# A change to a kernel

A Trainium2 kernel in Tile for eight cores. Each change is traced through the code before it is run; then its result is given, and at the end why.

## The inputs

From the reference program:

~~~python
kernel_name = 'mk_conv_preact_d2_conv_nhwc384_r2_4deea0'
~~~

The reference program's inputs, by name, type and shape, before any split over the cores:

~~~text
x: bfloat16 [16, 56, 56, 192]
L0_conv_W_attn: bfloat16 [192, 54]
L0_conv_b_attn: bfloat16 [54]
L0_conv_W_v: bfloat16 [192, 192]
L0_conv_b_v: bfloat16 [192]
L0_conv_W_proj: bfloat16 [192, 192]
L0_conv_b_proj: bfloat16 [192]
L1_conv_qkv_weight: bfloat16 [576, 192]
L1_conv_qkv_bias: bfloat16 [576]
L1_conv_proj_weight: bfloat16 [192, 192]
L1_conv_proj_bias: bfloat16 [192]
L1_conv_rel_pos_bias_table: bfloat16 [169, 12]
~~~

## The kernel

This version passes the check below. Parts that the changes do not touch are left out, as marked.

~~~python
import numpy as np
import ml_dtypes
import concourse.tile as tile
from concourse import mybir
from concourse.libnrt import ArmIdentity
from concourse.replica_groups import get_dma_mask_from_physical
BF = mybir.dt.bfloat16
F32 = mybir.dt.float32
ACTF = mybir.ActivationFunctionType
ALU = mybir.AluOpType
AX = mybir.AxisListType
ET = mybir.EngineType
NEG = -30000.0
LEAD = 16
_PHYS = {ArmIdentity(k, n=128).logical: ArmIdentity(k, n=128).pa for k in range(128)}
def input_shard_spec():
    return {"x": (("core_a", "core_b", "hbm"), None, None, None)}
def _const_arrays():
    c = {}
    c["ident"] = np.eye(128, dtype=np.float32)
    L = np.zeros((128, 3, 121), np.float32)
    for g in range(2):
        for ky in range(11):
            for kx in range(11):
                k = ky * 11 + kx
                for hh in range(3):
                    L[64 * g + hh * 9 + (ky % 3) * 3 + kx % 3, hh, k] = 1.0
                    for q in range(9):
                        if abs(ky - 1 - q) > 1:
                            L[64 * g + 32 + q, hh, k] = NEG
                        if abs(kx - 1 - q) > 1:
                            L[64 * g + 41 + q, hh, k] = NEG
    c["L"] = L.reshape(128, 363)
    A = np.zeros((128, 9, 2, 32), np.float32)
    A4 = np.zeros((128, 2, 2, 32), np.float32)
    for sy in range(3):
        for sx in range(3):
            for Y in range(6):
                for X in range(19):
                    A[Y * 19 + X, sy * 3 + sx, :, 3 * (Y % 3) + sy] = 1.0
                    A[Y * 19 + X, sy * 3 + sx, :, 9 + 3 * (X % 3) + sx] = 1.0
                    if Y == 0 and sy < 2:
                        A4[32 * sx + X, sy, :, sy] = 1.0
                        A4[32 * sx + X, sy, :, 9 + 3 * (X % 3) + sx] = 1.0
    c["A"] = A.reshape(128, 9 * 64)
    c["A4"] = A4.reshape(128, 128)
    E0 = np.zeros((85, 128), np.float32)
    for ky in range(7):
        for kx in range(7):
            i = (6 - ky) * 13 + 6 - kx
            for w in range(2):
                E0[i, 64 * w + ky * 7 + kx] = 1.0
    c["E0"] = E0
    def reg(r, last):
        return 0 if not last else (1 if r < 4 else 2)
    M = np.zeros((128, 4, 49), np.float32)
    for var in range(4):
# ... lines 58 to 64 left out
                        M[64 * w + k, var, q] = -100.0
    c["M"] = M.reshape(128, 4 * 49)
    O = np.zeros((128, 2, 32), np.float32)
    for e in range(2):
        O[:, e, 16 * e:16 * e + 16] = 1.0
    c["O"] = O.reshape(128, 64)
    ind = np.zeros((1, 58, 58), np.float32)
    ind[:, 1:57, 1:57] = 1.0
    c["ind"] = ind.reshape(1, 58 * 58)
    b = {k: v.astype(ml_dtypes.bfloat16) for k, v in c.items()}
    f = {}
    G = np.zeros((96, 96), np.float32)
    for i in range(96):
        G[i, i // 6 * 6:i // 6 * 6 + 6] = 1.0 / 6
    f["G"] = G
    qm = np.zeros((128, 2), np.float32)
    for p in range(128):
        qm[p, (p // 16) % 2] = 0.25
    f["qm"] = qm
    return b, f
def kernel(tc, ins, outs):
    nc = tc.nc
    out = outs[0]
    of = out[:, :, :, :].flatten()
    bconst, fconst = _const_arrays()
    stag = nc.dram_tensor("stag", [8, 2, 8, 98, 768], BF)
    from contextlib import ExitStack
    es = ExitStack()
    with es:
        cp = es.enter_context(tc.sbuf_pool(name="const", bufs=1))
        wk = es.enter_context(tc.sbuf_pool(name="work", bufs=2))
        sm = es.enter_context(tc.sbuf_pool(name="small", bufs=2))
        big = es.enter_context(tc.sbuf_pool(name="big", bufs=2))
        pp = es.enter_context(tc.psum_pool(name="ps", bufs=2))
        cur = [0]
        SHARE = {"P0": ("P", 2, 3024), "P1": ("P", 2, 3024), "vS": ("vS", 2, 1344), "lz1": ("vS", 2, 1344), "qA": ("ex", 1, 972), "qB": ("sh", 1, 972),
                 "R": ("R", 2, 1008), "O": ("R", 2, 1008), "xh": ("xh", 2, 1694), "Vz": ("xh", 2, 1694), "sh": ("sh", 1, 972), "ex": ("ex", 1, 972),
                 "junk": ("vS", 2, 1344), "wqr": ("P", 2, 3024), "bsb": ("P", 2, 3024), "wpr": ("vS", 2, 1344), "tsh": ("vS", 2, 1344)}
        def wt(shape, dt, name, b=None):
            import math
            b = cur[0] if b is None else b
            if name not in SHARE:
                return wk.tile(shape, dt, name=name, tag=f"{name}_{b}", bufs=1)
            tag, bufs, cols = SHARE[name]
            t = wk.tile([128, cols], BF, name=name, tag=f"{tag}_{b}", bufs=bufs)
            n = math.prod(shape[1:])
            v = t[0:shape[0], 0:n * (2 if dt == F32 else 1)]
            if dt == F32:
                v = v.bitcast(F32)
            if len(shape) > 2:
                names = "abcdefg"[:len(shape) - 1]
                v = v.rearrange(f"p ({' '.join(names)}) -> p {' '.join(names)}", **{names[i]: shape[i + 1] for i in range(len(names))})
            return v
        def smt(shape, dt, name):
            return sm.tile(shape, dt, name=name, tag=f"{name}_{cur[0]}", bufs=1)
        def psum(name):
            return pp.tile([128, 2, 512], F32, name=name, tag="psA", bufs=2)
        def psb(name):
            return pp.tile([128, 512], F32, name=name, tag="psB", bufs=4)
        nc.scalar.preload_act_table_set("natural_log_exp_and_others")
        xin = []
        for b in range(2):
            t = big.tile([128, 6272], BF, name=f"xin{b}", tag="big")
            v = t[0:112, 0:5376].rearrange("p (j c) -> p j c", j=28)
            xf = ins["x"][b].flatten().rearrange("(p j c) -> p j c", p=112, j=28)
            for j0 in range(0, 28, 7):
                nc.sync.dma_start(out=v[:, j0:j0 + 7], in_=xf[:, j0:j0 + 7])
            xin.append(v)
        warm = cp.tile([128, 512], BF, name="warm")
        nc.vector.memset(warm[:], 0.5)
        wps = psum("wps")
        for k in range(24):
            nc.tensor.matmul(wps[:, k % 2, :], lhsT=warm[:, 0:128], rhs=warm[:], start=True, stop=True)
        C = {}
        def load_const(k, eng):
            v, dt = (bconst[k], BF) if k in bconst else (fconst[k], F32)
            d = nc.inline_tensor(v, name="c_" + k)
            C[k] = cp.tile(list(v.shape), dt, name="k_" + k)
            eng.dma_start(out=C[k][:], in_=d[:, :])
        load_const("ident", nc.scalar)
        ident = C["ident"]
        dind = nc.inline_tensor(bconst["ind"], name="c_ind")
        xT = []
        for b in range(2):
            t = cp.tile([128, 2, 58, 58], BF, name=f"xT{b}")
            nc.gpsimd.memset(t[96:128].bitcast(F32), 0.0)
            nc.vector.memset(t[0:96, :, 0:58:57, :], 0.0)
            nc.vector.memset(t[0:96, :, :, 0:58:57], 0.0)
            nc.scalar.dma_start(out=t[96:97, 1].rearrange("p a b -> p (a b)"), in_=dind[:, :])
            xT.append(t)
        load_const("G", nc.scalar)
        wv = cp.tile([97, 2, 192], BF, name="wv")
        wa = cp.tile([97, 2, 54], BF, name="wa")
        nc.scalar.dma_start(out=wv[0:96], in_=ins["L0_conv_W_v"][:, :].rearrange("(c p) n -> p c n", c=2))
        nc.scalar.dma_start(out=wv[96:97, 1], in_=ins["L0_conv_b_v"][None, :])
        nc.scalar.dma_start(out=wa[0:96], in_=ins["L0_conv_W_attn"][:, :].rearrange("(c p) n -> p c n", c=2))
        nc.scalar.dma_start(out=wa[96:97, 1], in_=ins["L0_conv_b_attn"][None, :])
        wp0 = cp.tile([128, 2, 192], BF, name="wp0")
        nc.gpsimd.memset(wp0[96:128], 0.0)
        nc.scalar.dma_start(out=wp0[0:96], in_=ins["L0_conv_W_proj"][:, :].rearrange("(c p) n -> p c n", c=2))
        nc.scalar.dma_start(out=wp0[96:97, 1], in_=ins["L0_conv_b_proj"][None, :])
        for k in ("A", "A4", "L"):
            load_const(k, nc.scalar)
        for k in ("E0", "M", "O", "qm"):
            load_const(k, nc.sync)
        wqr = wt([96, 6, 192], BF, name="wqr", b=1)
        nc.sync.dma_start(out=wqr[:], in_=ins["L1_conv_qkv_weight"][:, :].rearrange("(a p) n -> p a n", a=6))
        wpr = wt([96, 2, 192], BF, name="wpr", b=1)
        nc.sync.dma_start(out=wpr[:], in_=ins["L1_conv_proj_weight"][:, :].rearrange("(a p) n -> p a n", a=2))
        qb_r = cp.tile([128, 6], BF, name="qb_r")
        qb = ins["L1_conv_qkv_bias"]
        nc.sync.dma_start(out=qb_r[:, 0:1], in_=qb[0:128].rearrange("(p a) -> p a", a=1))
        nc.sync.dma_start(out=qb_r[0:64, 1:2], in_=qb[128:192].rearrange("(p a) -> p a", a=1))
        nc.sync.dma_start(out=qb_r[0:96, 2:4], in_=qb[384:576].rearrange("(c p) -> p c", c=2))
        tb = ins["L1_conv_rel_pos_bias_table"]
        tsh = wt([85, 7, 84], BF, name="tsh", b=1)
        tab = tb[:, :].flatten()
        nc.sync.dma_start(out=tsh[:], in_=_overlap(tab, [[12, 85], [156, 7], [1, 84]]))
        wext = cp.tile([97, 2, 6, 5, 5], BF, name="wext")
        for c in range(2):
            P = 96 + c
            src = wa[0:P, c, :].rearrange("p (h i j) -> p h i j", h=6, i=3)
            for (i0, ni, si) in ((0, 3, 0), (3, 2, 0)):
                for (j0, nj, sj) in ((0, 3, 0), (3, 2, 0)):
                    for i in range(ni):
                        nc.gpsimd.tensor_copy(wext[0:P, c, :, i0 + i, j0:j0 + nj], src[:, :, si + i, sj:sj + nj])
        wqT = cp.tile([96, 2, 576], BF, name="wqT")
        wp1 = cp.tile([97, 2, 192], BF, name="wp1")
        bpr = cp.tile([97, 192], BF, name="bpr")
        Bt = cp.tile([128, 4, 6, 98], BF, name="Bt")
        qbf = cp.tile([128, 6], F32, name="qbf")
        nc.sync.dma_start(out=bpr[96:97, :], in_=ins["L1_conv_proj_bias"][None, :])
        def setup1():
            nc.vector.memset(qb_r[64:128, 1:2], 0.0)
            nc.vector.tensor_copy(qbf[:, 0:2], qb_r[:, 0:2])
            nc.vector.tensor_copy(qbf[0:96, 2:4], qb_r[0:96, 2:4])
            for a in range(6):
                for c in range(2):
                    tp = psb("tp")
                    tv = tp[0:96, 0:48].bitcast(BF)
                    nc.tensor.transpose(tv, wqr[:, a, 96 * c:96 * c + 96], ident[0:96, 0:96])
                    if a == 0:
                        pieces = [(0, 96, 0)]
                    elif a == 1:
                        pieces = [(0, 32, 96), (32, 64, 128)]
                    elif a == 2:
                        pieces = [(0, 96, 256)]
                    elif a == 3:
                        pieces = [(0, 32, 352), (32, 64, 192)]
                    if a < 4:
                        for (s0, n, d0) in pieces:
                            nc.vector.tensor_copy(wqT[:, c, d0:d0 + n], tv[:, s0:s0 + n])
                    else:
                        p0 = (a - 4) * 3
                        src = tv.rearrange("p (q e d) -> p e q d", q=3, e=2)
                        for e in range(2):
                            d0 = 384 + e * 96 + p0 * 16
                            nc.vector.tensor_copy(wqT[:, c, d0:d0 + 48].rearrange("p (q d) -> p q d", q=3), src[:, e])
            for a in range(2):
                for c in range(2):
                    tp = psb("tp")
                    tv = tp[0:96, 0:48].bitcast(BF)
                    nc.tensor.transpose(tv, wpr[:, a, 96 * c:96 * c + 96], ident[0:96, 0:96])
                    nc.vector.tensor_copy(wp1[0:96, c, 96 * a:96 * a + 96], tv)
            bps = psum("bps")
            for h2 in range(2):
                lo, n = (0, 4) if h2 == 0 else (4, 3)
                nc.tensor.matmul(bps[:, h2, 0:n * 84], lhsT=C["E0"][:], rhs=tsh[:, lo:lo + n, :].rearrange("p a b -> p (a b)"), start=True, stop=True)
            bsb = wt([128, 49, 12], F32, name="bsb", b=1)
            nc.vector.tensor_copy(bsb[:, 0:28, :].rearrange("p a b -> p (a b)"), bps[:, 0, 0:336])
            nc.vector.tensor_copy(bsb[:, 28:49, :].rearrange("p a b -> p (a b)"), bps[:, 1, 0:252])
            for var in range(4):
                nc.vector.tensor_tensor(
                    out=Bt[:, var].rearrange("p s (e q) -> p (s e) q", e=2),
                    in0=bsb[:].rearrange("p q h -> p h q"),
                    in1=C["M"][:, None, var * 49:var * 49 + 49].to_broadcast([128, 12, 49]),
                    op=ALU.add)
        x1T = [None, None]
        At = []
        for k in range(4):
            n = 9 if k % 2 == 0 else 2
            t = cp.tile([128, n, 2, 64], BF, name=f"At{k}")
            nc.vector.memset(t[:, :, :, 0:32], 0.0)
            nc.gpsimd.tensor_copy(t[:, :, :, 32:64], (C["A"] if n == 9 else C["A4"])[:].rearrange("p (a g c) -> p a g c", a=n, g=2))
            At.append(t)
        YT = []
        for k in range(2):
            t = cp.tile([128, 2, 504], BF, name=f"yT{k}")
            nc.gpsimd.memset(t[96:128].bitcast(F32), 0.0)
            nc.vector.memset(t[96:97, 1], 1.0)
            YT.append(t)
        XW = []
        for k in range(4):
            t = cp.tile([128, 2, 8, 64], BF, name=f"xw{k}")
            nc.gpsimd.memset(t[:].bitcast(F32), 0.0)
            XW.append(t)
        NUT = 4
        UT = []
        for k in range(NUT):
            t = cp.tile([128, 2, 7, 56], BF, name=f"UT{k}")
            nc.gpsimd.memset(t[96:128].bitcast(F32), 0.0)
            nc.vector.memset(t[96:97], 1.0)
            UT.append(t)
        stts = [None, None]
        eps = cp.tile([96, 1], F32, name="eps")
        nc.vector.memset(eps[:], 1e-5)
        def group_stats(st, tag):
            g = psb("gps")
            nc.tensor.matmul(g[0:96, 0:4], lhsT=C["G"][:], rhs=st[:].rearrange("p c k -> p (c k)"), start=True, stop=True)
            ge = smt([96, 2, 2], F32, name="ge")
            nc.vector.tensor_copy(ge[:].rearrange("p c k -> p (c k)"), g[0:96, 0:4])
            msq = smt([96, 2], F32, name="msq")
            nc.vector.tensor_tensor(out=msq[:], in0=ge[:, :, 0], in1=ge[:, :, 0], op=ALU.mult)
            var = smt([96, 2], F32, name="var")
            nc.vector.tensor_tensor(out=var[:], in0=ge[:, :, 1], in1=msq[:], op=ALU.subtract)
            nc.vector.tensor_scalar(var[:], var[:], 0.0, None, op0=ALU.max)
            lnv = smt([96, 2], F32, name="lnv")
            nc.scalar.activation(lnv[:], var[:], ACTF.Ln, bias=eps[:], scale=1.0)
            r = smt([96, 2], F32, name="r")
            nc.scalar.activation(r[:], lnv[:], ACTF.Exp, scale=-0.5)
            nm = smt([96, 2], BF, name="nm")
            nc.vector.tensor_scalar(nm[:], ge[:, :, 0], -1.0, None, op0=ALU.mult)
            return r, nm
        def l0(b):
            X = xin[b]
            T = xT[b]
            sums = smt([96, 2, 2, 4], F32, name="sums")
            for j0 in range(0, 28, 7):
                views = []
                for c in range(2):
                    tp = psb("xtp")
                    tv = tp[0:96, 0:392].bitcast(BF).rearrange("p (j q) -> p j q", j=7)
                    for j in range(7):
                        nc.tensor.transpose(tv[:, j, :], X[:, j0 + j, 96 * c:96 * c + 96], ident[0:112, 0:112])
                    src = tv.rearrange("p j (r h) -> p r h j", h=2)
                    dst = T[0:96, c, 1:57, 1:57].rearrange("p r (h j) -> p r h j", h=2)[:, :, :, j0:j0 + 7]
                    views.append((tv, src, dst))
                for c, what in ((0, 0), (1, 1), (1, 0), (0, 1)):
                    tv, src, dst = views[c]
                    if what == 0:
                        nc.vector.tensor_scalar(dst, src, 1.0, 0.0, op0=ALU.mult, op1=ALU.add, accum_out=sums[:, c, 0, j0 // 7:j0 // 7 + 1])
                    else:
                        junk = wt([96, 784], BF, name="junk")
                        nc.scalar.activation(junk[:].rearrange("p (j q) -> p j q", j=7), tv, ACTF.Square, accum_out=sums[:, c, 1, j0 // 7:j0 // 7 + 1])
                yield
            st = smt([96, 2, 2], F32, name="st")
            nc.vector.tensor_reduce(out=st[:].rearrange("p c k -> p (c k)"), in_=sums[:].rearrange("p c k s -> p (c k) s"), axis=AX.X, op=ALU.add)
            nc.vector.tensor_scalar(st[:], st[:], 1.0 / 3136, None, op0=ALU.mult)
            r, nm = group_stats(st, "a")
            wvf = wt([128, 2, 192], BF, name="wvf")
            wef = wt([128, 2, 6, 5, 5], BF, name="wef")
            nc.vector.memset(wvf[96:128], 0.0)
# ... lines 317 to 330 left out
            x1T[b] = big.tile([128, 6272], BF, name=f"x1T{b}", tag="big")[:].rearrange("p (c a b) -> p c a b", c=2, a=56)
            Rq = {}
            def logits(q):
                A_ps = psb("A")
                small = q == 3
                NY = 1 if small else 6
# ... lines 337 to 344 left out
                PR = 96 if small else 114
                F = ns * 54
                if small:
                    for sx in range(3):
                        for sy in range(2):
                            a, bb = (-sy) % 3, (-sx) % 3
                            for c in range(2):
                                P = 128
                                nc.tensor.matmul(A_ps[32 * sx:32 * sx + 32, 54 * sy:54 * sy + 54], lhsT=xs[0:P, c, sy, sx, 0:32], rhs=wef[0:P, c, :, a:a + 3, bb:bb + 3], start=(c == 0), stop=(c == 1))
                else:
                    for sy in range(3):
                        for sx in range(3):
                            s = sy * 3 + sx
                            a, bb = (-sy) % 3, (-sx) % 3
                            for c in range(2):
                                P = 128
                                nc.tensor.matmul(A_ps[0:114, 54 * s:54 * s + 54], lhsT=xs[0:P, c, sy, sx, :], rhs=wef[0:P, c, :, a:a + 3, bb:bb + 3], start=(c == 0), stop=(c == 1))
                v9 = A_ps[0:PR, 0:F].rearrange("p (g r) -> p g r", r=9)
                mx = wt([128, 54], F32, name="mx")
                nc.vector.tensor_reduce(out=mx[0:PR, 0:F // 9], in_=v9, axis=AX.X, op=ALU.max)
                sh = wt([128, 54, 9], F32, name="sh")
                shv = sh[0:PR, 0:F // 9]
                nc.vector.tensor_tensor(out=shv, in0=v9, in1=mx[0:PR, 0:F // 9, None].to_broadcast([PR, F // 9, 9]), op=ALU.subtract)
                ex = wt([128, 54, 9], F32, name="ex")
                nc.scalar.activation(ex[0:PR, 0:F // 9], shv, ACTF.Exp)
                zs = wt([128, 54], F32, name="zs")
                nc.vector.tensor_reduce(out=zs[0:PR, 0:F // 9], in_=ex[0:PR, 0:F // 9], axis=AX.X, op=ALU.add)
                lz = wt([128, 54], F32, name="lz")
                nc.scalar.activation(lz[0:PR, 0:F // 9], zs[0:PR, 0:F // 9], ACTF.Ln)
                at = At[(1 if small else 0) + 2 * b]
                for g in range(2):
                    nc.vector.tensor_tensor(
                        out=at[0:PR, :, g, 0:27].rearrange("p s (h r) -> p s h r", h=3),
                        in0=shv.rearrange("p (s g h) r -> p g s h r", s=ns, g=2)[:, g],
                        in1=lz[0:PR, 0:F // 9].rearrange("p (s g h) -> p g s h", s=ns, g=2)[:, g, :, :, None].to_broadcast([PR, ns, 3, 9]),
                        op=ALU.subtract)
                yield
                R = wt([128, 2, 9, 56], BF, name="R")
                Rq[q] = R
                if small:
                    R_ps = psb("R")
                    rv = R_ps[:, 0:112].rearrange("p (y x) -> p y x", y=2)
                    for sx in range(3):
                        NX = 19 if sx < 2 else 18
                        for sy in range(2):
                            nc.tensor.matmul(rv[:, sy, sx:56:3], lhsT=at[0:96, sy].rearrange("p a b -> p (a b)"), rhs=ident[0:96, 32 * sx:32 * sx + NX], start=True, stop=True)
                    nc.vector.tensor_copy(R[:, 0, 0:2, :].rearrange("p a b -> p (a b)"), R_ps[:, 0:112])
                else:
                    for t in range(2):
                        R_ps = psb("R")
                        rv = R_ps[:, 0:504].rearrange("p (y x) -> p y x", y=9)
                        iv = ident[0:114, 57 * t:57 * t + 57].rearrange("p (y x) -> p y x", y=3)
                        for sy in range(3):
                            for sx in range(3):
                                NX = 19 if sx < 2 else 18
                                nc.tensor.matmul(rv[:, sy:9:3, sx:56:3], lhsT=at[0:114, sy * 3 + sx].rearrange("p a b -> p (a b)"), rhs=iv[:, :, 0:NX], start=True, stop=True)
                        (nc.vector.tensor_copy if t == 0 else nc.scalar.copy)(R[:, t].rearrange("p a b -> p (a b)"), R_ps[:, 0:504])
                        if t == 0:
                            yield
            PV = {}
            def stA(ty):
                R = Rq[ty // 2]
                ny = 9 if ty < 6 else 2
                N = ny * 56
                y0 = 9 * ty
                xh = wt([128, 2, 7, 11, 11], BF, name="xh")
                nc.gpsimd.memset(xh[:, :, 6, :, 4:11], 0.0)
                nr = 11 if ty < 6 else 4
                if ty == 6:
                    nc.gpsimd.memset(xh[:, :, :, 4:11, :], 0.0)
                for c in range(2):
                    P = 128
                    rows_ = T[0:P, c, y0:y0 + nr, :]
                    ho = xh[0:P, c, :, 0:nr]
                    nc.gpsimd.tensor_copy(ho[:, 0:6, :, 0:9].rearrange("p x a b -> p a x b"), rows_[:, :, 0:54].rearrange("p a (x b) -> p a x b", x=6))
                    nc.gpsimd.tensor_copy(ho[:, 0:5, :, 9:11].rearrange("p x a b -> p a x b"), rows_[:, :, 9:54].rearrange("p a (x b) -> p a x b", x=5)[:, :, :, 0:2])
                    nc.gpsimd.tensor_copy(ho[:, 5, :, 9:11], rows_[:, :, 54:56])
                    nc.gpsimd.tensor_copy(ho[:, 6, :, 0:4], rows_[:, :, 54:58])
                P0 = wt([121, 3, 2, 504], BF, name="P0")
                for hh in range(3):
                    S = psum("S0")
                    for g in range(2):
                        nc.tensor.matmul(S[0:121, g, 0:N], lhsT=C["L"][64 * g:64 * g + 64, hh * 121:hh * 121 + 121], rhs=R[64 * g:64 * g + 64, ty % 2, 0:ny].rearrange("p a b -> p (a b)"), start=True, stop=True)
                    nc.scalar.activation(P0[:, hh, :, 0:N], S[0:121, :, 0:N], ACTF.Exp)
                    yield
                vS = wt([121, 7, 192], BF, name="vS")
                for x0 in range(0, 7, 2):
                    nx = min(2, 7 - x0)
                    V = psb("V0")
                    for x in range(nx):
                        for c in range(2):
                            nc.tensor.matmul(V[0:121, 192 * x:192 * x + 192], lhsT=xh[:, c, x0 + x].rearrange("p a b -> p (a b)"), rhs=wvf[:, c], start=(c == 0), stop=(c == 1))
                    (nc.vector.tensor_copy if x0 in (0, 4) else nc.scalar.copy)(vS[:, x0:x0 + nx].rearrange("p b n -> p (b n)"), V[0:121, 0:192 * nx])
                    if x0 < 6:
                        yield
                PV[ty] = (P0, vS)
                yield
            def stB(ty):
                ny = 9 if ty < 6 else 2
                N = ny * 56
                y0 = 9 * ty
                P0, vS = PV.pop(ty)
                yT = YT[b]
                for g in range(2):
                    Y = psb("Y0")
                    yv = Y[:, 0:N].rearrange("p (y x) -> p y x", y=ny)
                    pv_ = P0[:, :, g, 0:N].rearrange("p h (y x) -> p h y x", y=ny)
                    for x in range(7):
                        x1 = min(9 * x + 9, 56)
                        for hh in range(3):
                            h = 3 * g + hh
                            nc.tensor.matmul(yv[32 * hh:32 * hh + 32, :, 9 * x:x1], lhsT=vS[:, x, 32 * h:32 * h + 32], rhs=pv_[:, hh, :, 9 * x:x1], start=True, stop=True)
                    (nc.vector.tensor_copy if g == 0 else nc.scalar.copy)(yT[0:96, g, 0:N], Y[0:96, 0:N])
                    yield
                rows = [(0, 3, 53), (3, 9, 0)] if ty == 0 else [(0, ny, y0 - 3)]
                for co in range(2):
                    Xp = psb("Xp")
                    for ci in range(2):
                        nc.tensor.matmul(Xp[0:96, 0:N], lhsT=wp0[:, ci, 96 * co:96 * co + 96], rhs=yT[:, ci, 0:N], start=(ci == 0), stop=(ci == 1))
                    pv = Xp[0:96, 0:N].rearrange("p (y x) -> p y x", y=ny)
                    for r0, r1, d0 in rows:
                        for (xa, xb, xd) in ((3, 56, 0), (0, 3, 53)):
                            dst = x1T[b][0:96, co, d0:d0 + r1 - r0, xd:xd + xb - xa]
                            nc.vector.tensor_tensor(out=dst, in0=pv[:, r0:r1, xa:xb], in1=T[0:96, co, 1 + y0 + r0:1 + y0 + r1, 1 + xa:1 + xb], op=ALU.add)
                    if co == 0:
                        yield
            for st_ in ["q0", "q1", "a0", "a1", "b0", "q2", "a2", "b1", "a3", "b2", "q3", "a4", "b3", "a5", "b4", "a6", "b5", "b6"]:
                if st_ == "a0" and b == 0:
                    cur[0] = 1
                    setup1()
                    cur[0] = 0
                    yield
                yield from {"q": logits, "a": stA, "b": stB}[st_[0]](int(st_[1]))
                yield
            stt = smt([96, 2, 7, 6], F32, name="stt")
            for co in range(2):
                for k in range(7):
                    nc.vector.bn_stats(out=stt[:, co, k, :], in_=x1T[b][0:96, co, 8 * k:8 * k + 8].rearrange("p a b -> p (a b)"))
            stts[b] = stt
            yield
        def l1(b, cc_send):
            X1 = x1T[b]
# ... lines 487 to 494 left out
            r, nm = group_stats(st, "b")
            wq = wt([128, 2, 576], BF, name="wq")
            nc.vector.memset(wq[96:128], 0.0)
            for c in range(2):
                nc.vector.tensor_scalar(wq[0:96, c], wqT[:, c], r[:, c:c + 1], None, op0=ALU.mult)
            wvn = wt([96, 2, 192], BF, name="wvn")
            for c in range(2):
                nc.gpsimd.tensor_copy(wvn[:, c].rearrange("p (q e d) -> p e q d", q=6, e=2), wq[0:96, c, 384:576].rearrange("p (e q d) -> p e q d", e=2, q=6))
            bq = psb("bq")
            for k, (m0, n) in enumerate(((0, 128), (128, 64))):
                for c in range(2):
                    nc.tensor.matmul(bq[0:n, k:k + 1], lhsT=wq[0:96, c, m0:m0 + n], rhs=nm[:, c:c + 1], start=(c == 0), stop=(c == 1))
            for cc in range(2):
                for c in range(2):
                    nc.tensor.matmul(bq[0:96, 2 + cc:3 + cc], lhsT=wvn[:, c, 96 * cc:96 * cc + 96], rhs=nm[:, c:c + 1], start=(c == 0), stop=(c == 1))
            bqs = smt([128, 4], F32, name="bqs")
            nc.vector.tensor_tensor(out=bqs[:, 0:1], in0=bq[:, 0:1], in1=qbf[:, 0:1], op=ALU.add)
            nc.vector.tensor_tensor(out=bqs[0:64, 1:2], in0=bq[0:64, 1:2], in1=qbf[0:64, 1:2], op=ALU.add)
            nc.vector.tensor_tensor(out=bqs[0:96, 2:4], in0=bq[0:96, 2:4], in1=qbf[0:96, 2:4], op=ALU.add)
            qbias = smt([128, 2, 2], F32, name="qbias")
            nc.vector.tensor_scalar(qbias[:, 0], C["qm"][:], bqs[:, 0:1], None, op0=ALU.mult)
            nc.vector.tensor_scalar(qbias[0:64, 1], C["qm"][0:64], bqs[0:64, 1:2], None, op0=ALU.mult)
            bvl = smt([96, 2, 97], BF, name="bvl")
            nc.vector.memset(bvl[:], 0.0)
            nc.vector.tensor_copy(bvl[:, :, 96], bqs[0:96, 2:4])
            fr = psb("fr")
            for c in range(2):
                nc.tensor.matmul(fr[0:97, 0:192], lhsT=bvl[:, c], rhs=wp1[0:96, c], start=(c == 0), stop=(c == 1))
            wpf = wt([128, 2, 192], BF, name="wpf")
            nc.vector.memset(wpf[96:128], 0.0)
            nc.gpsimd.tensor_copy(wpf[0:96], wp1[0:96])
            nc.vector.tensor_tensor(out=wpf[96:97, 1], in0=fr[96:97, 0:192], in1=bpr[96:97], op=ALU.add)
            ST = {}
# ... lines 528 to 532 left out
            yield
            def sX(wy):
                xw = XW[2 * b + wy % 2]
                for c in range(2):
                    nc.gpsimd.tensor_copy(xw[0:96, c, :, 0:49].rearrange("p n (r c) -> p n r c", r=7), X1[0:96, c, 7 * wy:7 * wy + 7].rearrange("p r (n c) -> p n r c", c=7))
            def sA(wy):
                xw = XW[2 * b + wy % 2]
                xr = [xw[:, c, :, 0:49] for c in range(2)]
# ... lines 541 to 543 left out
                kB = wt([64, 8, 49], BF, name="kB")
                def qk_mm(ps, m0):
                    for c in range(2):
                        nc.tensor.matmul(ps, lhsT=wq[:, c, m0:m0 + 128], rhs=xr[c], start=(c == 0), stop=(c == 1))
                def win(ap):
                    return ap.rearrange("p (x t) -> p x t", x=8)
                q1 = psb("q1")
# ... lines 551 to 554 left out
                q1 = psb("q1")
                qk_mm(q1[:, 0:392], 128)
                for e in range(2):
                    nc.vector.tensor_scalar(qB[:, :, e], win(q1[0:64, 0:392]), C["qm"][0:64, e:e + 1], qbias[0:64, 1, e:e + 1], op0=ALU.mult, op1=ALU.add)
                nc.vector.tensor_copy(kB[:], win(q1[64:128, 0:392]))
                yield
                q2 = psb("q2")
# ... lines 562 to 578 left out
            def sB(wy):
# ... lines 580 to 582 left out
                for s2 in range(3):
                    S = psum("S1")
# ... lines 585 to 598 left out
            def sC(wy):
                vz, P1 = ST[wy]
                ut = UT[2 * b + wy % 2]
                for cc in range(2):
                    lz = wt([96, 2, 196], F32, name="lz1")
                    UU = [psb("U") for w in range(2)]
# ... lines 605 to 608 left out
                                nc.tensor.matmul(UU[w][32 * sp:32 * sp + 32, 196:392], lhsT=C["O"][64 * w:64 * w + 49, 32 * e:32 * e + 32], rhs=P1[64 * w:64 * w + 49, s, :, 49 * e:49 * e + 49], start=(e == 0), stop=(e == 1))
# ... lines 610 to 625 left out
            def sD(wy):
                ut = ST.pop(wy)
                O = wt([98, 768], BF, name="O")
# ... lines 629 to 658 left out
        o4 = out[:, :, :, :].rearrange("(r b) y x c -> r b y x c", b=2)
        def store(b, wy):
            pieces = [(7 * wy + 3, 0, 7)] if wy < 7 else [(52, 0, 4), (0, 4, 7)]
            sv = stag[:, b, wy].rearrange("r p f -> r (p f)").rearrange("r (y x) -> r y x", y=7)
            for y, r0, r1 in pieces:
                d = o4[:, b, y:y + r1 - r0].rearrange("r y x c -> r y (x c)")
                nc.sync.dma_start(out=d[:, :, 576:10752], in_=sv[:, r0:r1, 0:10176])
                nc.sync.dma_start(out=d[:, :, 0:576], in_=sv[:, r0:r1, 10176:10752])
        with tc.collective(replica_groups=[list(range(8))], shared_outs=[stag[:, :, :, :, :]], sems=16) as cc:
            def send(b, wy, O):
                sem = cc.sems[b * 8 + wy]
                for arm in tc.SwitchCoreId([ET.Pool, ET.SP], n=128):
# ... lines 671 to 679 left out
                    else:
                        tgt = _PHYS[base]
                        cc.remote_dma(stag[rk, b, wy], O[:], remote_sem=sem, pid=tgt.pnc, routing_id=tgt.rid, dma_engine_mask=get_dma_mask_from_physical(arm.pa.phys, tgt.phys))
            def img(b):
                yield from l0(b)
                yield from l1(b, send)
# ... lines 686 to 688 left out
            while any(alive):
# ... lines 690 to 697 left out
                n0 += 1
def _overlap(flat, dims):
    from concourse.bass import AP
    return AP(flat.tensor, flat.offset, dims)
~~~

## The check

Each version is built for the chip and then run in the instruction-level simulator with its race detector on. The run must end, and the outputs must be finite and agree with the reference within bounds. A version can fail by a data race, a semaphore race, a deadlock, NaN or inf, wrong values, a read of memory that it has not written, or a refusal by the build. The simulator fills memory that was never written with NaN and refuses most reads of bytes that still belong to an earlier tile. Tile gives a tile its slot at its first write; tiles of one tag take their slots in the order in which the code first writes them, while other ready work may be reordered; a deadlock over slots is found when the kernel is built. The race detector takes semaphore waits and drains, with what follows from them, as order. Queue order serves between TensorE's matmuls and transposes, except in the row-tile case below; on another engine it does not order a compute instruction's write after an earlier compute instruction's read, whatever the distance. It also counts as data races, when nothing orders them, two engines on one PSUM bank and 32-partition quadrant, reads included; two matmuls from different row tiles of one tiling mode into one bank and quadrant; and two Pool instructions in which different Q7 cores both read or both write the same 16 partitions, the cores being counted from each operand's start partition. A wait on an engine's compute instruction covers its earlier compute instructions. Most reads of SBUF or PSUM bytes last written under another tensor's name are refused, padding included.

## Change 1, to the kernel above

~~~diff
--- before.py
+++ after.py
@@ -71,6 +71,7 @@
     ind = np.zeros((1, 58, 58), np.float32)
     ind[:, 1:57, 1:57] = 1.0
     c["ind"] = ind.reshape(1, 58 * 58)
+    c["cb"] = np.concatenate([c.pop(k) for k in ("A", "A4", "L", "M", "O")], axis=1)
     b = {k: v.astype(ml_dtypes.bfloat16) for k, v in c.items()}
     f = {}
     G = np.zeros((96, 96), np.float32)
@@ -98,7 +99,7 @@
         pp = es.enter_context(tc.psum_pool(name="ps", bufs=2))
         cur = [0]
         SHARE = {"P0": ("P", 2, 3024), "P1": ("P", 2, 3024), "vS": ("vS", 2, 1344), "lz1": ("vS", 2, 1344), "qA": ("ex", 1, 972), "qB": ("sh", 1, 972),
-                 "R": ("R", 2, 1008), "O": ("R", 2, 1008), "xh": ("xh", 2, 1694), "Vz": ("xh", 2, 1694), "sh": ("sh", 1, 972), "ex": ("ex", 1, 972),
+                 "R": ("R", 2, 1008), "O": ("R", 2, 1008), "vP": ("xh", 2, 1694), "Vz": ("xh", 2, 1694), "sh": ("sh", 1, 972), "ex": ("ex", 1, 972),
                  "junk": ("vS", 2, 1344), "wqr": ("P", 2, 3024), "bsb": ("P", 2, 3024), "wpr": ("vS", 2, 1344), "tsh": ("vS", 2, 1344)}
         def wt(shape, dt, name, b=None):
             import math
@@ -122,19 +123,6 @@
         def psb(name):
             return pp.tile([128, 512], F32, name=name, tag="psB", bufs=4)
         nc.scalar.preload_act_table_set("natural_log_exp_and_others")
-        xin = []
-        for b in range(2):
-            t = big.tile([128, 6272], BF, name=f"xin{b}", tag="big")
-            v = t[0:112, 0:5376].rearrange("p (j c) -> p j c", j=28)
-            xf = ins["x"][b].flatten().rearrange("(p j c) -> p j c", p=112, j=28)
-            for j0 in range(0, 28, 7):
-                nc.sync.dma_start(out=v[:, j0:j0 + 7], in_=xf[:, j0:j0 + 7])
-            xin.append(v)
-        warm = cp.tile([128, 512], BF, name="warm")
-        nc.vector.memset(warm[:], 0.5)
-        wps = psum("wps")
-        for k in range(24):
-            nc.tensor.matmul(wps[:, k % 2, :], lhsT=warm[:, 0:128], rhs=warm[:], start=True, stop=True)
         C = {}
         def load_const(k, eng):
             v, dt = (bconst[k], BF) if k in bconst else (fconst[k], F32)
@@ -142,30 +130,53 @@
             C[k] = cp.tile(list(v.shape), dt, name="k_" + k)
             eng.dma_start(out=C[k][:], in_=d[:, :])
         load_const("ident", nc.scalar)
+        load_const("G", nc.scalar)
         ident = C["ident"]
+        xin = []
+        for b in range(2):
+            t = big.tile([128, 6272], BF, name=f"xin{b}", tag="big")
+            xin.append(t[0:112, 0:5376].rearrange("p (j c) -> p j c", j=28))
+        def load_x(b):
+            xf = ins["x"][b].flatten().rearrange("(p j c) -> p j c", p=112, j=28)
+            for j0 in range(0, 28, 7):
+                nc.sync.dma_start(out=xin[b][:, j0:j0 + 7], in_=xf[:, j0:j0 + 7])
+        load_x(0)
+        warm = cp.tile([128, 512], BF, name="warm")
+        nc.vector.memset(warm[:], 0.5)
+        wps = psum("wps")
+        for k in range(8):
+            nc.tensor.matmul(wps[:, k % 2, :], lhsT=warm[:, 0:128], rhs=warm[:], start=True, stop=True)
         dind = nc.inline_tensor(bconst["ind"], name="c_ind")
         xT = []
+        XF = []
         for b in range(2):
-            t = cp.tile([128, 2, 58, 58], BF, name=f"xT{b}")
+            t = cp.tile([128, 2, 3392], BF, name=f"xT{b}")
+            XF.append(t)
+            T = t[:, :, 0:3364].rearrange("p c (a b) -> p c a b", a=58)
             nc.gpsimd.memset(t[96:128].bitcast(F32), 0.0)
-            nc.vector.memset(t[0:96, :, 0:58:57, :], 0.0)
-            nc.vector.memset(t[0:96, :, :, 0:58:57], 0.0)
-            nc.scalar.dma_start(out=t[96:97, 1].rearrange("p a b -> p (a b)"), in_=dind[:, :])
-            xT.append(t)
-        load_const("G", nc.scalar)
+            nc.vector.memset(t[0:96, :, 3364:3392], 0.0)
+            nc.vector.memset(T[0:96, :, 0:58:57, :], 0.0)
+            nc.vector.memset(T[0:96, :, :, 0:58:57], 0.0)
+            xT.append(T)
+        nc.sync.dma_start(out=XF[0][96:97, 1, 0:3364], in_=dind[:, :])
         wv = cp.tile([97, 2, 192], BF, name="wv")
         wa = cp.tile([97, 2, 54], BF, name="wa")
-        nc.scalar.dma_start(out=wv[0:96], in_=ins["L0_conv_W_v"][:, :].rearrange("(c p) n -> p c n", c=2))
-        nc.scalar.dma_start(out=wv[96:97, 1], in_=ins["L0_conv_b_v"][None, :])
-        nc.scalar.dma_start(out=wa[0:96], in_=ins["L0_conv_W_attn"][:, :].rearrange("(c p) n -> p c n", c=2))
-        nc.scalar.dma_start(out=wa[96:97, 1], in_=ins["L0_conv_b_attn"][None, :])
+        nc.sync.dma_start(out=wa[0:96], in_=ins["L0_conv_W_attn"][:, :].rearrange("(c p) n -> p c n", c=2))
+        nc.sync.dma_start(out=wa[96:97, 1], in_=ins["L0_conv_b_attn"][None, :])
+        nc.sync.dma_start(out=wv[0:96], in_=ins["L0_conv_W_v"][:, :].rearrange("(c p) n -> p c n", c=2))
+        nc.sync.dma_start(out=wv[96:97, 1], in_=ins["L0_conv_b_v"][None, :])
+        load_const("cb", nc.sync)
+        o = 0
+        for k, n in (("A", 576), ("A4", 128), ("L", 363), ("M", 196), ("O", 64)):
+            C[k] = C["cb"][:, o:o + n]
+            o += n
+        load_x(1)
+        nc.sync.dma_start(out=XF[1][96:97, 1, 0:3364], in_=dind[:, :])
         wp0 = cp.tile([128, 2, 192], BF, name="wp0")
         nc.gpsimd.memset(wp0[96:128], 0.0)
-        nc.scalar.dma_start(out=wp0[0:96], in_=ins["L0_conv_W_proj"][:, :].rearrange("(c p) n -> p c n", c=2))
-        nc.scalar.dma_start(out=wp0[96:97, 1], in_=ins["L0_conv_b_proj"][None, :])
-        for k in ("A", "A4", "L"):
-            load_const(k, nc.scalar)
-        for k in ("E0", "M", "O", "qm"):
+        nc.sync.dma_start(out=wp0[0:96], in_=ins["L0_conv_W_proj"][:, :].rearrange("(c p) n -> p c n", c=2))
+        nc.sync.dma_start(out=wp0[96:97, 1], in_=ins["L0_conv_b_proj"][None, :])
+        for k in ("E0", "qm"):
             load_const(k, nc.sync)
         wqr = wt([96, 6, 192], BF, name="wqr", b=1)
         nc.sync.dma_start(out=wqr[:], in_=ins["L1_conv_qkv_weight"][:, :].rearrange("(a p) n -> p a n", a=6))
@@ -195,6 +206,14 @@
         qbf = cp.tile([128, 6], F32, name="qbf")
         nc.sync.dma_start(out=bpr[96:97, :], in_=ins["L1_conv_proj_bias"][None, :])
         def setup1():
+            for t in YT:
+                nc.gpsimd.memset(t[96:128].bitcast(F32), 0.0)
+                nc.gpsimd.memset(t[96:97, 1].bitcast(F32), ONE2)
+            for t in XW:
+                nc.gpsimd.memset(t[:].bitcast(F32), 0.0)
+            for t in UT:
+                nc.gpsimd.memset(t[96:128].bitcast(F32), 0.0)
+                nc.gpsimd.memset(t[96:97].bitcast(F32), ONE2)
             nc.vector.memset(qb_r[64:128, 1:2], 0.0)
             nc.vector.tensor_copy(qbf[:, 0:2], qb_r[:, 0:2])
             nc.vector.tensor_copy(qbf[0:96, 2:4], qb_r[0:96, 2:4])
@@ -247,24 +266,11 @@
             nc.vector.memset(t[:, :, :, 0:32], 0.0)
             nc.gpsimd.tensor_copy(t[:, :, :, 32:64], (C["A"] if n == 9 else C["A4"])[:].rearrange("p (a g c) -> p a g c", a=n, g=2))
             At.append(t)
-        YT = []
-        for k in range(2):
-            t = cp.tile([128, 2, 504], BF, name=f"yT{k}")
-            nc.gpsimd.memset(t[96:128].bitcast(F32), 0.0)
-            nc.vector.memset(t[96:97, 1], 1.0)
-            YT.append(t)
-        XW = []
-        for k in range(4):
-            t = cp.tile([128, 2, 8, 64], BF, name=f"xw{k}")
-            nc.gpsimd.memset(t[:].bitcast(F32), 0.0)
-            XW.append(t)
-        NUT = 4
-        UT = []
-        for k in range(NUT):
-            t = cp.tile([128, 2, 7, 56], BF, name=f"UT{k}")
-            nc.gpsimd.memset(t[96:128].bitcast(F32), 0.0)
-            nc.vector.memset(t[96:97], 1.0)
-            UT.append(t)
+        YT = [cp.tile([128, 2, 504], BF, name=f"yT{k}") for k in range(2)]
+        XW = [cp.tile([128, 2, 8, 64], BF, name=f"xw{k}") for k in range(4)]
+        UT = [cp.tile([128, 2, 7, 56], BF, name=f"UT{k}") for k in range(4)]
+        ONE2 = float(np.array([0x3F803F80], np.uint32).view(np.float32)[0])
+        vD = [nc.dram_tensor(f"vD{b}", [3392, 192], BF) for b in range(2)]
         stts = [None, None]
         eps = cp.tile([96, 1], F32, name="eps")
         nc.vector.memset(eps[:], 1e-5)
@@ -402,24 +408,34 @@
                         if t == 0:
                             yield
             PV = {}
+            def vall():
+                for k0 in range(0, 27, 6):
+                    n = min(6, 27 - k0)
+                    vP = wt([128, 6, 192], BF, name="vP")
+                    for k in range(k0, k0 + n, 2):
+                        nk = min(2, 27 - k)
+                        V = psb("V0")
+                        for x in range(nk):
+                            M = min(128, 3392 - 128 * (k + x))
+                            for c in range(2):
+                                nc.tensor.matmul(V[0:M, 192 * x:192 * x + 192], lhsT=XF[b][:, c, 128 * (k + x):128 * (k + x) + M], rhs=wvf[:, c], start=(c == 0), stop=(c == 1))
+                        M = 128 if k < 26 else 64
+                        (nc.vector.tensor_copy if (k // 2) % 2 == 0 else nc.scalar.copy)(vP[0:M, k - k0:k - k0 + nk].rearrange("p b n -> p (b n)"), V[0:M, 0:192 * nk])
+                        yield
+                    if k0 < 24:
+                        nc.sync.dma_start(out=vD[b][128 * k0:128 * (k0 + 6), :].rearrange("(j p) c -> p j c", p=128), in_=vP[:])
+                    else:
+                        nc.sync.dma_start(out=vD[b][3072:3328, :].rearrange("(j p) c -> p j c", p=128), in_=vP[:, 0:2])
+                        nc.sync.dma_start(out=vD[b][3328:3392, :], in_=vP[0:64, 2])
             def stA(ty):
                 R = Rq[ty // 2]
                 ny = 9 if ty < 6 else 2
                 N = ny * 56
                 y0 = 9 * ty
-                xh = wt([128, 2, 7, 11, 11], BF, name="xh")
-                nc.gpsimd.memset(xh[:, :, 6, :, 4:11], 0.0)
-                nr = 11 if ty < 6 else 4
-                if ty == 6:
-                    nc.gpsimd.memset(xh[:, :, :, 4:11, :], 0.0)
-                for c in range(2):
-                    P = 128
-                    rows_ = T[0:P, c, y0:y0 + nr, :]
-                    ho = xh[0:P, c, :, 0:nr]
-                    nc.gpsimd.tensor_copy(ho[:, 0:6, :, 0:9].rearrange("p x a b -> p a x b"), rows_[:, :, 0:54].rearrange("p a (x b) -> p a x b", x=6))
-                    nc.gpsimd.tensor_copy(ho[:, 0:5, :, 9:11].rearrange("p x a b -> p a x b"), rows_[:, :, 9:54].rearrange("p a (x b) -> p a x b", x=5)[:, :, :, 0:2])
-                    nc.gpsimd.tensor_copy(ho[:, 5, :, 9:11], rows_[:, :, 54:56])
-                    nc.gpsimd.tensor_copy(ho[:, 6, :, 0:4], rows_[:, :, 54:58])
+                nk = 11 if ty < 6 else 4
+                K = 11 * nk
+                vS = wt([121, 7, 192], BF, name="vS")
+                nc.sync.dma_start(out=vS[0:K], in_=_overlap(vD[b][:, :].flatten()[y0 * 58 * 192:], [[58 * 192, nk], [192, 11], [9 * 192, 7], [1, 192]]))
                 P0 = wt([121, 3, 2, 504], BF, name="P0")
                 for hh in range(3):
                     S = psum("S0")
@@ -427,16 +443,6 @@
                         nc.tensor.matmul(S[0:121, g, 0:N], lhsT=C["L"][64 * g:64 * g + 64, hh * 121:hh * 121 + 121], rhs=R[64 * g:64 * g + 64, ty % 2, 0:ny].rearrange("p a b -> p (a b)"), start=True, stop=True)
                     nc.scalar.activation(P0[:, hh, :, 0:N], S[0:121, :, 0:N], ACTF.Exp)
                     yield
-                vS = wt([121, 7, 192], BF, name="vS")
-                for x0 in range(0, 7, 2):
-                    nx = min(2, 7 - x0)
-                    V = psb("V0")
-                    for x in range(nx):
-                        for c in range(2):
-                            nc.tensor.matmul(V[0:121, 192 * x:192 * x + 192], lhsT=xh[:, c, x0 + x].rearrange("p a b -> p (a b)"), rhs=wvf[:, c], start=(c == 0), stop=(c == 1))
-                    (nc.vector.tensor_copy if x0 in (0, 4) else nc.scalar.copy)(vS[:, x0:x0 + nx].rearrange("p b n -> p (b n)"), V[0:121, 0:192 * nx])
-                    if x0 < 6:
-                        yield
                 PV[ty] = (P0, vS)
                 yield
             def stB(ty):
@@ -444,6 +450,7 @@
                 N = ny * 56
                 y0 = 9 * ty
                 P0, vS = PV.pop(ty)
+                K = 121 if ty < 6 else 44
                 yT = YT[b]
                 for g in range(2):
                     Y = psb("Y0")
@@ -453,7 +460,7 @@
                         x1 = min(9 * x + 9, 56)
                         for hh in range(3):
                             h = 3 * g + hh
-                            nc.tensor.matmul(yv[32 * hh:32 * hh + 32, :, 9 * x:x1], lhsT=vS[:, x, 32 * h:32 * h + 32], rhs=pv_[:, hh, :, 9 * x:x1], start=True, stop=True)
+                            nc.tensor.matmul(yv[32 * hh:32 * hh + 32, :, 9 * x:x1], lhsT=vS[0:K, x, 32 * h:32 * h + 32], rhs=pv_[0:K, hh, :, 9 * x:x1], start=True, stop=True)
                     (nc.vector.tensor_copy if g == 0 else nc.scalar.copy)(yT[0:96, g, 0:N], Y[0:96, 0:N])
                     yield
                 rows = [(0, 3, 53), (3, 9, 0)] if ty == 0 else [(0, ny, y0 - 3)]
@@ -468,13 +475,13 @@
                             nc.vector.tensor_tensor(out=dst, in0=pv[:, r0:r1, xa:xb], in1=T[0:96, co, 1 + y0 + r0:1 + y0 + r1, 1 + xa:1 + xb], op=ALU.add)
                     if co == 0:
                         yield
-            for st_ in ["q0", "q1", "a0", "a1", "b0", "q2", "a2", "b1", "a3", "b2", "q3", "a4", "b3", "a5", "b4", "a6", "b5", "b6"]:
+            for st_ in ["q0", "v0", "q1", "a0", "a1", "b0", "q2", "a2", "b1", "a3", "b2", "q3", "a4", "b3", "a5", "b4", "a6", "b5", "b6"]:
                 if st_ == "a0" and b == 0:
                     cur[0] = 1
                     setup1()
                     cur[0] = 0
                     yield
-                yield from {"q": logits, "a": stA, "b": stB}[st_[0]](int(st_[1]))
+                yield from ({"q": logits, "a": stA, "b": stB}[st_[0]](int(st_[1])) if st_ != "v0" else vall())
                 yield
             stt = smt([96, 2, 7, 6], F32, name="stt")
             for co in range(2):
~~~

### Trace

1. Hunks in order.
 - `_const_arrays`: A, A4, L, M, O are popped into one array `cb`.
 - `SHARE`: `xh` becomes `vP`, tag `xh`, 2 slots, 1694 columns.
 - Prelude: loads move to the sync queue and are reordered; warm matmuls go from 24 to 8; `xT` becomes `[128, 2, 3392]` with view `T`; C entries become slices of `cb`.
 - `setup1`: takes over the YT, XW, UT memsets, with `ONE2`.
 - `vD`: two DRAM tensors [3392, 192].
 - `vall`: V for every position, psB tiles, `vP` tiles, DMAs to `vD`.
 - `stA`: xh and its matmuls go; `vS` is filled by DMA from `vD`.
 - `stB`: contracts over 0:K, with K = 121 or 44.
 - Step list: `"v0"` is inserted between `"q0"` and `"q1"`.

2. `cb`: the widths 576, 128, 363, 196, 64 sum to 1327, and all five arrays have 128 rows. Offsets are 0, 576, 704, 1067, 1263. bf16 needs only 2-byte alignment, which the Trainium skill's SBUF page gives as the operand rule, so odd offsets are legal. E0 (85 rows), ident and ind stay separate keys, and `load_const("E0", ...)` still finds its own. Closed.

3. `xT` padding: is every byte of `XF[b][:, c, ...]` written before `vall` reads it? Partitions 96:128 get the Pool memset, then row 96 of c=1 gets `dind` (3364 elements). Partitions 0:96 get borders by memset, 3364:3392 by memset, and the interior from the transposes. The last slice starts at 128·26 = 3328 with M = 64, ending at 3392. All are under one tile name.

4. `vall` trips. k0=0: n=6, k=0,2,4, nk=2, V columns 0:384 in one bank. k0=12 is alike. k0=24: n=3; k=24 has nk=2, M=128; k=26 has nk=1, M=64. The copy writes `vP[0:64, 2]`, and the DMAs take `vP[:, 0:2]` and `vP[0:64, 2]` only. No unwritten byte is sent. Each `start` clears bits of the bank but not data, and the x=0 group has finished by then, as the Trainium skill's PSUM page describes. Size 6·192 = 1152 fits 1694.

5. `stA` source bounds. ty=0: rows 0..10, x up to 10+54=64, highest position 10·58+64 = 644. ty=5: y0=45, highest 55·58+64 = 3254. ty=6: y0=54, nk=4, highest 57·58+64 = 3370, below 3392. Positions past column 57 wrap into the next row where zeros stood before. For x=6 the queries are columns 54 and 55 (q=0,1), so kx ≥ 4 has `abs(kx - 1 - q) > 1` and gets NEG. exp gives 0, times a finite V. Values hold.

6. `stB` with K=44: ty=6 has queries q=0,1 in y, so ky ≥ 4 is masked too and leaving it out changes nothing. Both operands start at partition 0 as before, so no second row tile arises in a bank.

7. The DMA into `vS[0:K]` has shape [K, 7, 192] against [nk, 11, 7, 192]. Element counts agree (121·7·192). The Trainium skill's DMA page chooses the engine count from each side's own slowest dim, giving 11 here. Whether the builder accepts unequal ranks is not settled by any printed line. Ordering of the `vD` read after its writes rests on Tile tracking this raw DRAM tensor; sharing nc.sync alone would not order them. This stays open.

8. `setup1` memsets: `ONE2` is 0x3F803F80, two bf16 ones. `YT` is first read in stB, after setup1 in image 0's code. `t[96:97]` begins in the same Q7 core's partitions as `t[96:128]`, and Tile orders the two overlapping writes. Closed.

9. `vall` also adds yields, and setup1 sits later in the step list. Who waits on setup1? The prelude writes `wpr` and `tsh` with `b=1`, both under tag `vS_1`, which has 2 slots. Their only printed readers are in `setup1`: `nc.tensor.transpose(tv, wpr[...])` and `rhs=tsh[...]`. Image 1's `junk` also takes `vS_1`. It cannot get a slot until setup1 has run, so image 1's l0 must be emitted after setup1.

10. Count of image 0's yields ahead of setup1. Before: 4 in the transpose loop, q0 gives 2+1, q1 gives 2+1, total 10 plus any in the left-out lines 317 to 330. So setup1 is emitted in about the 11th resume. After: `vall` yields 3+3+3+3+2 = 14, plus 1 after the step, total 25. So setup1 is in about the 26th resume.

11. The driver is left out in part (lines 686 to 688 and 690 to 697). What is printed is `LEAD = 16`, with no printed use, and `n0 += 1` in the loop. A lead of 16 rounds lies beyond the old 11 and short of the new 26. If n0 counts one resume of image 0 per round, image 1 now starts about ten resumes before setup1. The diff does not touch LEAD.

12. Followed through. Image 1, j0=0: two psB tiles `xtp`; the DVE copies run, but both Square activations need `junk` in `vS_1`, held by `wpr` and `tsh`. Two psB tiles stay held. j0=7: two more `xtp` tiles take the remaining psB slots, of 4 in all, and their Squares wait as well. Next in psB order come vall's `V0` and later setup1's `tp`, the tiles that would let `wpr` go. psB slots follow code order, so `tp` cannot pass `xtp`. The cycle: junk waits for wpr, wpr waits for tp, tp waits for psB, psB waits for the Square into junk. No reordering breaks it.

13. Could `tsh` free a slot alone? Its reader is the `bps` matmul, on psA, which does not wait for psB. `E0` and `tsh` come by DMA, so that matmul may run early by reordering. That would free one slot if slots are returned out of order, and Squares could then cycle through it. Yet `bps` needs `psum("bps")` in psA order and stands after the `tp` tiles in the code. In the printed lines psA is used before it only by `wps`, so this escape is conceivable if the scheduler looks that far ahead. It softens step 12 without closing it.

14. Weighing. Address, mask and write coverage hold. The leading fault is the slot cycle over `vS_1` and psB, found when the kernel is built; it depends on the unseen use of LEAD and on how far the scheduler reorders. Next come the DRAM ordering and the unequal DMA ranks of step 7, both unresolved. The forecast is a deadlock at build.

Verdict before the run: it deadlocks (chance of passing: 35 in 100).

### Result

The version deadlocked.

~~~text
concourse.bass_interp.DeadlockException: Deadlock detected!
Tile xs_1088 (needed by I-1089, InstTensorCopy from kernel.py::349) is waiting for a slot of tag 'xs_0' of pool 'work' (bufs=1); all of that tag's slots are held by xs_692.
Tile junk_495 (needed by I-496, InstActivation from kernel.py::314) is waiting for a slot of tag 'vS_1' of pool 'work' (bufs=2); all of that tag's slots are held by tsh_171, wpr_165.
Tile V0_530 (needed by I-531, InstMatmult from kernel.py::421) is waiting for a slot of tag 'psB' of pool 'ps' (bufs=4); all of that tag's slots are held by xtp_478, xtp_486, xtp_508, xtp_516.
Tile vS_1173 (needed by I-1174, InstDMACopy from kernel.py::438) is waiting for a slot of tag 'vS_0' of pool 'work' (bufs=2); all of that tag's slots are held by vS_870, vS_919.
If the tiles on a line above must be live at the same time, raise bufs= for their tag or give some of them another tag.
Core 0, ins I-497, InstTensorScalarPtr from kernel.py::311 deadlocked waiting for instruction I-496, InstActivation from kernel.py::314 to complete in instruction I-497
Core 0, ins I-499, InstActivation from kernel.py::314 deadlocked waiting for instruction I-496, InstActivation from kernel.py::314 to start in instruction I-499
Core 0, ins I-526, InstActivation from kernel.py::314 deadlocked waiting for instruction I-499, InstActivation from kernel.py::314 to start in instruction I-526
Core 0, ins I-527, InstTensorScalarPtr from kernel.py::311 deadlocked waiting for instruction I-526, InstActivation from kernel.py::314 to complete in instruction I-527
Core 0, ins I-532, InstMatmult from kernel.py::421 deadlocked waiting for instruction I-531, InstMatmult from kernel.py::421 to start in instruction I-532
Core 0, ins I-533, InstMatmult from kernel.py::421 deadlocked waiting for instruction I-532, InstMatmult from kernel.py::421 to start in instruction I-533
Core 0, ins I-535, InstTensorCopy from kernel.py::423 deadlocked waiting for instruction I-532, InstMatmult f
~~~

## Trying a fix

Steps 9 to 12 found it: `junk_495` waits for tag `vS_1`, held by `tsh_171` and `wpr_165`; `V0_530` waits for `psB`, held by four `xtp` tiles. The inserted `"v0"` set it off. `setup1` has to precede the yields of `vall`, so its trigger moves there.

~~~diff
--- before.py
+++ after.py
@@ -477,5 +477,5 @@
                         yield
             for st_ in ["q0", "v0", "q1", "a0", "a1", "b0", "q2", "a2", "b1", "a3", "b2", "q3", "a4", "b3", "a5", "b4", "a6", "b5", "b6"]:
-                if st_ == "a0" and b == 0:
+                if st_ == "v0" and b == 0:
                     cur[0] = 1
                     setup1()
~~~

The printed yields of image 0 before `setup1` fall from 25 to 7, below the 10 of the passing version, so both `vS_1` slots should have their readers in the code before image 1 asks for `junk`. No tile is added. The order of the `vD` reads after the writes, and the values through the DRAM round trip, were hidden by the deadlock and remain the main risk. Chance of passing: 76 in 100.

The patched version was refused by the build.

~~~text
ValueError: Unable to balance aps with more than 3 dims for APs vS_870 and vD0 with shapes [121, 7, 1, 192] and [11, 11, 7, 192]; aps [[1344, 121], [192, 7], [1, 1], [1, 192]] and [[11136, 11], [192, 11], [1728, 7], [1, 192]]
Generated at kernel.py:438
ant_traceback:   File "test.py", line 546, in test_kernel
_ret = kernel(tc, ins, outs)
File "kernel.py", line 702, in kernel
next(gens[b])
File "kernel.py", line 691, in img
yield from l0(b)
File "kernel.py", line 484, in l0
yield from ({"q": logits, "a": stA, "b": stB}[st_[0]](int(st_[1])) if st_ != "v0" else vall())
File "kernel.py", line 438, in stA
nc.sync.dma_start(out=vS[0:K], in_=_overlap(vD[b][:, :].flatten()[y0 * 58 * 192:], [[58 * 192, nk], [192, 11], [9 * 192, 7], [1, 192]]))
[cut]
~~~

### A second try, on top of the first

The slot cycle is no longer reported, and a fault that it hid now shows, the one step 7 left open. The message, cut in its traceback, concerns `stA` at line 438. The `vS_870` side is [121, 7, 192] with an added 1; `vD0` is [11, 11, 7, 192]. The source steps 11136, 192 and 1728 do not merge: 11 · 192 = 2112 is not 11136, and 7 · 1728 = 12096 is not 192. The pair needs four dims where balancing allows three. A repair has to make the two sides balance within three dims. Cutting by window row gives [11, 7, 192] on both sides, on partitions 11 · ky onward. The printed `vP` stores already match in three dims.

~~~diff
--- before.py
+++ after.py
@@ -436,5 +436,6 @@
                 K = 11 * nk
                 vS = wt([121, 7, 192], BF, name="vS")
-                nc.sync.dma_start(out=vS[0:K], in_=_overlap(vD[b][:, :].flatten()[y0 * 58 * 192:], [[58 * 192, nk], [192, 11], [9 * 192, 7], [1, 192]]))
+                for ky in range(nk):
+                    nc.sync.dma_start(out=vS[11 * ky:11 * ky + 11], in_=_overlap(vD[b][:, :].flatten()[(y0 + ky) * 58 * 192:], [[192, 11], [9 * 192, 7], [1, 192]]))
                 P0 = wt([121, 3, 2, 504], BF, name="P0")
                 for hh in range(3):
~~~

Each load now has three dims of equal length on both sides, with the last contiguous, and `nk` loads fill exactly the 121 or 44 partitions that `stB` reads. The highest source row stays 57 · 58 + 64 = 3370, below 3392. The count grows to 70 loads per image. Remaining risks are the order of these raw DRAM reads after the `vP` stores, and a fault at a later stage of the build or run. Chance of passing: 80 in 100.

The patched version passed the check.

The run confirms both repairs together, values and the order around `vD` included; it was not run on a chip. The patch cures both faults for the check and keeps the round trip. It gives up the single load per stripe: 11 or 4 replace it. The first try's "has to precede the yields of `vall`" is one placement that works, not shown to be the only one, and it counts only printed yields: the driver that decides when image 1 starts is left out.

## Why change 1 failed

Two rules decide it. By the check's text, tiles of one tag are first written in code order, so a tile that would release a slot cannot pass another image's tiles that hold its own tag. Before the change, `setup1` stood after 10 printed yields, likely ahead of image 1's `junk`; the driver is left out.

The second fault is a limit in the build's message: the two sides of a DMA must balance within three dims. Before the change `vS` was filled by engine copies from PSUM, so no such DMA existed.

On a chip. The build stops while the instructions are being ordered, so no program exists and nothing reaches a chip.

The trace in hindsight. The forecast was right. Step 10 and the slot cycle at the end of step 12 decided it, and the counts 10, 14 and 25 recount correctly.

Step 12's "the DVE copies run" is false: per j0 only the c=0 copy runs. The message has I-497 waiting for I-496 and I-527 for I-526.

Step 9's "must be emitted after setup1" is too strong: one j0 round holds two of four `psB` slots and leaves two for `tp`.

Step 11 guessed at the driver; the deadlock confirms image 1's four `xtp` ahead of `V0_530`, not the ten resumes. Step 13's escape did not occur: `tsh_171` was still held.

Step 7's 11 engines fit only the stripes with `nk` = 11; by the same rule the last one, 44 against 4, would give 4. Step 7 left two points open. The load was refused for its dims, once the slot cycle was gone. The order around `vD` held in the patched version, which passed with that load split by window row.

To carry over. When yields are inserted ahead of a setup step in interleaved generators, recount which image's tiles are now emitted before it. Check whether any of them shares a tag with tiles that only that setup releases while holding the PSUM slots the setup needs. For any DMA, count the dims that the two sides need together after merging, most of all where the source overlaps itself.
